# A change to a kernel

A Trainium2 kernel in raw Bass. Each change is traced through the code before it is run; then its result is given, and at the end why.

## The inputs

From the reference program:

~~~python
kernel_name = 'mk_cond_seq_d1_seqx_r4_0b3fc7'
_drawn_inputs = setup_inputs
def setup_inputs(seed: int=0):
    np.random.seed(seed)
    _w = jnp.asarray
    def _rec_inputs():
        import jax
        import jax.numpy as jnp
        _rk = jax.random.key(seed)
        x = -0.0003929 + 0.9999 * jax.random.normal(jax.random.fold_in(_rk, 1), (128, 64, 256), jnp.float32)
        _lenS = 64 - jax.random.randint(jax.random.fold_in(_rk, 7), (128,), 0, max(1, 64 // 4) + 1, jnp.int32)
        _lenS2 = 64 - jax.random.randint(jax.random.fold_in(_rk, 8), (128,), 0, max(1, 64 // 4) + 1, jnp.int32)
        cond_256 = -0.0209273 + 1.04763 * jax.random.normal(jax.random.fold_in(_rk, 11), (128, 64), jnp.float32)
        return (x, cond_256)
    x, cond_256 = _rec_inputs()
    def _L0_cond_setup():
        import jax, jax.numpy as jnp
        import numpy as np
        EPS = 1e-06
        def act_quant(x):
            scale = 127.0 / jnp.clip(jnp.max(jnp.abs(x), axis=-1, keepdims=True), 1e-05, None)
            return jnp.clip(jnp.round(x * scale), -128.0, 127.0) / scale
        def weight_quant(w):
            scale = 1.0 / jnp.clip(jnp.mean(jnp.abs(w)), 1e-05, None)
            return jnp.clip(jnp.round(w * scale), -1.0, 1.0) / scale
        key = jax.random.key(seed)
        k0, k1, k2, k3, k4 = jax.random.split(key, 5)
        B, S, D, FF, C = (4, 1024, 256, 1024, 64)
        return {'x': jax.random.normal(k0, (B, S, D), jnp.float32), 'cond': jax.random.normal(k1, (B, C), jnp.float32), 'norm_w': jax.random.normal(k2, (D, C), jnp.float32) * 0.02, 'up_w': jax.random.normal(k3, (2 * FF, D), jnp.float32) * 0.02, 'down_w': jax.random.normal(k4, (D, FF), jnp.float32) * 0.02}
    _L0_cond_all = _L0_cond_setup()
    _L0_cond_in = {k: v for k, v in _L0_cond_all.items() if k in ('norm_w', 'up_w', 'down_w')}
    del _L0_cond_all
    return {'x': x, 'cond_256': cond_256, 'L0_cond_norm_w': _L0_cond_in['norm_w'], 'L0_cond_up_w': _L0_cond_in['up_w'], 'L0_cond_down_w': _L0_cond_in['down_w']}
def setup_inputs(seed=0):
    import zlib
    import numpy as np
    out = dict(_drawn_inputs(seed))
    spreads = {}
    factors = {'cond_256': 8.0, 'L0_cond_norm_w': 8.0}
    for name, (base, spread) in spreads.items():
        noise = np.random.default_rng([zlib.crc32(name.encode()), seed]).standard_normal(out[name].shape)
        drawn = base * np.exp(spread * noise) if base else spread * noise
        out[name] = jnp.asarray(drawn.astype(out[name].dtype))
    for name, factor in factors.items():
        out[name] = (out[name] * factor).astype(out[name].dtype)
    return out
~~~

## The kernel

This version passes the check below. Parts that the changes do not touch are left out, as marked.

~~~python
import concourse.bass as bass
from concourse import mybir
from contextlib import ExitStack
def cond_bitlinear_ffn(nc: bass.Bass, x, cond_norm, up_wT, down_wT, out):
    fp32, fp16, bf16 = mybir.dt.float32, mybir.dt.float16, mybir.dt.bfloat16
    int16, int32 = mybir.dt.int16, mybir.dt.int32
    ALU, ACT, AX = mybir.AluOpType, mybir.ActivationFunctionType, mybir.AxisListType
    P = 128
    B, S, D = x.shape
    C = cond_norm.shape[0]
    FF = down_wT.shape[0]
    KD = D // P
    NF = FF // P
    NG = 4
# ... lines 15 to 17 left out
    BT = TOK // S
    SP_B = P // BT
    CW = 512
    NJ = FF // CW
    VAL, GATE = 0, 1
    AHEAD = 2
    F32G = 2
    XS, HS, QS, US, HA = 6, 3, 6, 3, 4
    DEQ = 16
# ... lines 27 to 33 stand in the diff
    QMIN = 1e-5
    TINY = 1e-30
    TOP, H_ROOM = 2.0 ** 10, 2.0 ** -2
    EXP_BITS = 0x7F800000
    GRID = 2.0 ** -24
    x_tiles = x.rearrange("b s d -> (b s) d").rearrange("(t p n) d -> t p (n d)", p=P, n=NG)
    out_tiles = out.rearrange("b s d -> (b s) d").rearrange("(t p n) d -> t p (n d)", p=P, n=NG)
    def quantised(g):
        if g < 8:
            return max(0, g - 2)
        return min(G, g - 1 if g < W1 else g)
    def downed(g):
        behind = 5 if g < 10 else 4 if g < W1 else 3 if g < G else 0
        return max(0, min(G, g - behind))
    def paired(g):
        return W0 <= g < W1
    def hcount(g):
        return g + 1 - F32G if g < W0 else W0 - F32G + g - W1 + 1
# ... lines 52 to 57 stand in the diff
    def last_early(place):
        last = NJ * W0 - 1
        return last - (last - place) % US + 1
    scale_dram = nc.dram_tensor("scale_dram", [B, D], fp32).ap()
    ctx = ExitStack()
    with ctx:
        def sb(name, shape, dt):
            return ctx.enter_context(nc.sbuf_tensor(name, shape, dt))
        def pb(name, shape, dt=fp32):
            return ctx.enter_context(nc.psum_tensor(name, shape, dt))
        def sem(name):
            return ctx.enter_context(nc.semaphore(name))
        ident = sb("ident", [P, P], fp32)
        ident_16 = sb("ident_16", [P, P], fp16)
# ... lines 72 to 77 stand in the diff
        scaleT = sb("scaleT", [P, KD, BT], fp32)
        hT32 = sb("hT32", [P, F32G, KD, P], fp32)
        cond_rep = sb("cond_rep", [C, BT, SP_B], fp32)
        scale_nat = sb("scale_nat", [P, D], fp32)
        scale_tok = sb("scale_tok", [P, 2, D], fp32)
        maxima = sb("maxima", [P, 2 + 2 * NJ], fp32)
        top = sb("top", [4, NJ], fp32)
# ... lines 85 to 92 left out
        w_in = sb("w_in", [P, NJ, 2, KD, CW], fp32)
        w_hi = sb("w_hi", [P, NJ, 2, KD, CW], fp16)
        w_lo = sb("w_lo", [P, NJ, 2, KD, CW], fp16)
        wt_hi = sb("wt_hi", [P, NJ, 2, KD, CW], fp16)
        wt_lo = sb("wt_lo", [P, NJ, 2, KD, CW], fp16)
        wj_hi = sb("wj_hi", [P, 3, CW], fp16)
        wj_lo = sb("wj_lo", [P, 3, CW], fp16)
        dw = sb("dw", [P, NF, D], fp32)
        dw_abs = sb("dw_abs", [P, NF, D], bf16)
        dw_int = sb("dw_int", [P, NF, D], int16)
        dw_q = sb("dw_q", [P, NF, D], bf16)
# ... lines 104 to 107 left out
        x_sb = sb("x_sb", [P, XS, NG, D], fp32)
        squares_out = sb("squares_out", [P, 2, NG, D], bf16)
# ... lines 110 to 113 left out
        h = sb("h", [P, 2, D], fp32)
        h_hl = sb("h_hl", [P, 2, 2, D], fp16)
# ... lines 116 to 121 left out
        cross = sb("cross", [P, NJ, CW], fp32)
        val_b = sb("val_b", [P, NJ, CW], fp32)
        hT = sb("hT", [P, HS, 2, KD, P], fp16)
        gel = sb("gel", [P, US + 1, CW], fp32)
        act_h = sb("act_h", [P, HA, NJ, CW], fp32)
# ... lines 127 to 135 left out
        y_out = sb("y_out", [P, 2, NG, D], fp32)
        ps_gate = [pb(f"ps_gate{i}", [P, CW]) for i in range(US)]
        ps_val = [pb(f"ps_val{i}", [P, CW]) for i in range(US)]
        ps_y = [pb(f"ps_y{i}", [P, CW]) for i in range(2)]
        ps_grow = [ps_gate[0], ps_gate[1]]
        ps_cross = [ps_val[0], ps_val[1]]
        ps_first = [ps_gate[2], ps_val[2]]
        u_last = unit(G - 1, NJ - 1)
# ... lines 144 to 153 stand in the diff
        scale_stored = sem("scale_stored")
        scale_loaded = [sem(f"scale_loaded{i}") for i in range(2)]
        hT_loaded = [sem(f"hT_loaded{i}") for i in range(HS)]
        qT_loaded = [sem(f"qT_loaded{i}") for i in range(QS)]
        y_stored = [sem(f"y_stored{i}") for i in range(2)]
        own_loaded = [sem(f"own_loaded{i}") for i in range(2)]
        sums_loaded = [sem(f"sums_loaded{i}") for i in range(2)]
# ... lines 161 to 176 left out
        gate_b_ready = sem("gate_b_ready")
        val_a_ready = sem("val_a_ready")
        one_copied = sem("one_copied")
        cross_copied = sem("cross_copied")
        gelu_a_ready = sem("gelu_a_ready")
        gelu_b_ready = sem("gelu_b_ready")
        u2_crossed = sem("u2_crossed")
# ... lines 184 to 189 stand in the diff
        lo_ready = sem("lo_ready")
        y_summed = sem("y_summed")
        setup_step = sem("setup_step")
        rep_ready = sem("rep_ready")
        scaleT_ready = sem("scaleT_ready")
        hT32_ready = sem("hT32_ready")
        scale_ready = sem("scale_ready")
# ... lines 197 to 228 left out
        xT_turned = sem("xT_turned")
        nat_summed = sem("nat_summed")
        rep_summed = sem("rep_summed")
# ... lines 232 to 239 left out
        def _(sp):
            def load_w(j, s):
                sp.dma_start(w_in[:, j, s, :, :], up_wT[:, j, s, :, :]).then_inc(w_loaded[j][s], 16)
            def load_x(t):
                if t >= XS:
                    sp.wait_ge(y_summed, NG * (t - XS + 1))
                sp.dma_start(x_sb[:, t % XS, :, :].rearrange("p n d -> p (n d)"), x_tiles[t, :, :])\
                    .then_inc(x_loaded[t % XS], 16)
            def load_scale(t):
                if t == 1:
                    sp.wait_ge(scale_stored, 16)
                if t >= 2:
                    last = NG * (t - 1) - 1
                    if paired(last):
                        sp.wait_ge(pair_mul, last - W0 + 1)
                    else:
                        sp.wait_ge(hmul_ready, hcount(last))
                rows = scale_dram[BT * t:BT * (t + 1), :].unsqueeze(1).broadcast_to([BT, SP_B, D])
                sp.dma_start(scale_tok[:, t % 2, :], rows).then_inc(scale_loaded[t % 2], 16)
            def turn_h(g):
                i = hcount(g) - 1
                sp.wait_ge(lo_ready, hcount(g))
                if i >= HS:
                    sp.wait_ge(val_ready, unit(hgroup(i - HS), NJ - 1) + 1)
                sp.dma_start_transpose(out=hT[:, i % HS, :, :, :].rearrange("p s k t -> p (s k) t"),
                                       in_=h_hl[:, g % 2, :, :].rearrange("p s d -> p (s d)"))\
                    .then_inc(hT_loaded[i % HS], 16)
            def turn_own(i):
                sp.wait_ge(own_lo, i + 1)
                if i >= 2:
                    sp.wait_ge(gate_b_ready, NJ * (i - 1))
                sp.dma_start_transpose(out=ownT[:, i % 2, :, :, :].rearrange("p s b t -> p (s b) t"),
                                       in_=own_hl[:, i % 2, :, :, :].rearrange("p s b t -> p (s b t)"))\
                    .then_inc(own_loaded[i % 2], 16)
            def turn_sums(i):
                sp.wait_ge(sums_lo, i + 1)
                if i >= 2:
                    sp.wait_ge(val_a_ready, NJ * (i - 1))
                sp.dma_start_transpose(out=sumsT[:, i % 2, :, :, :].rearrange("p s b t -> p (s b) t"),
                                       in_=sums_hl[:, i % 2, :, :, :].rearrange("p s b t -> p (s b t)"))\
                    .then_inc(sums_loaded[i % 2], 16)
            def turn_q(g):
                sp.wait_ge(q_ready, g + 1)
                if g >= QS:
                    sp.wait_ge(y_ready, g - QS + 1)
                sp.dma_start_transpose(out=qT[:, g % QS, :, :], in_=q_grid[:, g % 2, :])\
                    .then_inc(qT_loaded[g % QS], 16)
            def store(t):
                sp.wait_ge(y_summed, NG * (t + 1))
# ... lines 289 to 295 stand in the diff
            load_w(1, GATE)
            load_w(1, VAL)
            load_x(1)
            sp.wait_ge(scale_ready, 1)
            sp.dma_start(scale_dram, scale_nat[:, :]).then_inc(scale_stored, 16)
            turn_h(2)
            load_scale(1)
            turn_h(3)
            sp.dma_start(dw[:, :, :], down_wT.rearrange("(f p) d -> p f d", p=P)).then_inc(dw_loaded, 16)
# ... lines 305 to 316 left out
            def turn_quantised(g):
                for i in range(quantised(g - 1), min(quantised(g), G - 1)):
# ... lines 319 to 327 left out
            for i in range(NP):
# ... lines 329 to 332 left out
                else:
                    turn_h(W1)
                    turn_h(W1 + 1)
# ... lines 336 to 340 left out
            turn_quantised(W1 - 1)
            for g in range(W1, G + 2):
# ... lines 343 to 346 left out
            for n in range(NG):
                if n < NG - 1:
                    sp.wait_ge(y_summed, NG * (NT - 1) + n + 1)
                else:
                    sp.wait_ge(last_y, 1)
                sp.dma_start(out_tiles[NT - 1, :, n * D:(n + 1) * D], y_out[:, (NT - 1) % 2, n, :])\
                    .then_inc(y_stored[(NT - 1) % 2], 16)
            sp.wait_ge(y_stored[0], 16 * (NT // 2))
            sp.wait_ge(y_stored[1], 16 * (NT // 2 - 1 + NG))
        @block.gpsimd
        def _(pool):
# ... lines 358 to 408 left out
                g, j = W0 + 2 * (p // NJ) + 1, p % NJ
                pool.wait_ge(val_b_ready, p + 1)
                pool.wait_ge(gelu_b_ready, p + 1)
                pool.wait_ge(q_ready, g - HA + 1)
                nc.gpsimd.tensor_tensor(act_h[:, g % HA, j, :], val_b[:, p % 2, :], gel[:, 2 + p % 2, :], ALU.mult)\
                    .then_inc(h_b_ready, 1)
            def weight_sums(j):
# ... lines 416 to 421 stand in the diff
                nc.gpsimd.tensor_tensor(g0, v0, g0, ALU.subtract).then_inc(wt_sum, 1)
                pool.wait_ge(wt_sum, 4 * j + 1)
                nc.gpsimd.tensor_tensor(v0, v1, v0, ALU.subtract).then_inc(wt_sum, 1)
                pool.wait_ge(wt_sum, 4 * j + 2)
                nc.gpsimd.tensor_tensor(v1, v1, g0, ALU.subtract).then_inc(wt_sum, 1)
                pool.wait_ge(wt_sum, 4 * j + 3)
                nc.gpsimd.tensor_tensor(g1, g1, v1, ALU.subtract).then_inc(wt_sum, 1)
            nc.gpsimd.memset(half_neg[:, :], -0.5).then_inc(const_ready, 1)
            nc.gpsimd.memset(eps[:, :], EPS).then_inc(const_ready, 1)
            nc.gpsimd.memset(ident[:, :], 0.0).then_inc(const_ready, 1)
            nc.gpsimd.memset(ones[:, :], 1.0).then_inc(const_ready, 1)
            pool.wait_ge(const_ready, 4)
            nc.gpsimd.affine_select(out=ident[:, :], in_=ident[:, :], compare_op=ALU.not_equal, fill=1.0,
# ... lines 435 to 437 left out
            nc.gpsimd.tensor_copy(ident_16[:, :], ident[:, :]).then_inc(ident16_ready, 1)
# ... lines 439 to 457 left out
            for p in range(NPH):
                i, g = p // NJ, W0 + p
                if p % NJ == 0:
# ... lines 461 to 464 left out
                    elif i + 2 == NP:
                        low_part(W1)
                        low_part(W1 + 1)
# ... lines 468 to 476 left out
            for g in range(W1, G - AHEAD):
                low_part(g + AHEAD)
        @block.scalar
        def _(act):
            def square(t, n):
# ... lines 482 to 487 left out
                return nc.scalar.activation(squares_out[:, t % 2, n, :], x_sb[:, t % XS, n, :], ACT.Square,
                                            scale=D ** -0.5, accum_out=msq[:, t % 2, n:n + 1])
            def high_part(g):
                i = hcount(g) - 1
                act.wait_ge(hmul_ready, hcount(g))
                if i >= 2:
                    act.wait_ge(hT_loaded[(i - 2) % HS], 16 * ((i - 2) // HS + 1))
                nc.scalar.copy(h_hl[:, g % 2, 0, :], h[:, g % 2, :]).then_inc(hi_ready, 1)
            def w_high(j):
                act.wait_ge(recip_ready, 1 + j)
                for s in (GATE, VAL):
                    col = 1 + 2 * j + (s if j == 0 else 0)
                    nc.scalar.activation(w_hi[:, j, s, :, :], w_in[:, j, s, :, :], ACT.Copy,
                                         scale=recip[:, col:col + 1]).then_inc(whi_ready, 1)
            def gelu(g, j):
                u = unit(g, j)
                if g < F32G:
                    act.wait_ge(rms_ready, 1)
                    scale = rms[:, 0, g:g + 1]
                else:
                    scale = comp[:, j, GATE:GATE + 1]
                if g == F32G:
                    act.wait_ge(comp_ready, j + 1)
                if NJ * W0 <= u < NJ * W0 + US:
                    if u % US == 2:
                        act.wait_ge(h_b_ready, NPH - 1)
                    else:
                        act.wait_ge(h_a_ready, NPH - 1 + u % US)
                elif u >= US:
                    act.wait_ge(h_ready, before(u))
                act.wait_ge(gate_ready, u + 1)
                nc.scalar.activation(gel[:, u % US, :], ps_gate[u % US][:, :], ACT.Gelu, scale=scale)\
                    .then_inc(gelu_ready, 1)
# ... lines 521 to 544 left out
            def gelu_a(p):
                act.wait_ge(h_a_ready if p >= 2 else h_ready, p - 1 if p >= 2 else last_early(p % 2))
                act.wait_ge(gate_a_ready, p + 1)
                nc.scalar.activation(gel[:, p % 2, :], ps_first[p % 2][:, :], ACT.Gelu, scale=comp[:, 1, GATE:GATE + 1])\
                    .then_inc(gelu_a_ready, 1)
            def gelu_b(p):
# ... lines 551 to 555 left out
                nc.scalar.activation(gel[:, 2 + p % 2, :], ps_grow[p % 2][:, :], ACT.Gelu, scale=comp[:, 1, GATE:GATE + 1])\
                    .then_inc(gelu_b_ready, 1)
            def quantise_here(g):
                if g == AS_HERE[0]:
                    act.wait_ge(q_ready, g)
                act.wait_ge(qT_loaded[(g - 2) % QS], 16 * ((g - 2) // QS + 1))
                act.wait_ge(trec_ready, g + 1)
                nc.scalar.activation(q_grid[:, g % 2, :], act_h[:, g % HA, :, :].rearrange("p j c -> p (j c)"), ACT.Copy,
                                     scale=trec[:, g % 2:g % 2 + 1]).then_inc(q_ready, 1)
            def weight_sum_high(j, s):
                act.wait_ge(wt_sum, 4 * (j + 1))
                act.wait_ge(recip_ready, 2)
                nc.scalar.activation(wt_hi[:, j, s, :, :], w_in[:, j, s, :, :], ACT.Copy, scale=recip[:, 3:4])\
                    .then_inc(wt_hi_ready, 1)
            def last_take():
                act.wait_ge(last_turned[0], 1)
                nc.scalar.copy(qT_last[:, 0:NF // NJ, :].rearrange("p f t -> p (f t)").bitcast(int16),
                               ps_gate[(u_last + 1) % US][:, :].bitcast(int16)[:, 0:CW]).then_inc(last_qT[0], 1)
            for n in range(F32G):
                nc.scalar.dma_start(x_sb[:, 0, n, :], x_tiles[0, :, n * D:(n + 1) * D]).then_inc(x_first[n], 16)
            act.wait_ge(const_ready, 1)
            nc.scalar.activation(table[:, :], half_neg[:, 0:1], ACT.Gelu).then_inc(table_ready, 1)
            square(0, 0)
            square(0, 1).then_inc(msq_ready, 1)
# ... lines 580 to 594 stand in the diff
                    square(t, n)
                    ins = square(t, n + 1)
# ... lines 597 to 603 stand in the diff
                    own_high(g + AHEAD - W0)
                if g == 3:
                    act.wait_ge(dw_loaded, 16)
                    nc.scalar.activation(dw_abs[:, :, :], dw[:, :, :], ACT.Abs, accum_out=dsum[:, :])\
                        .then_inc(dsum_ready, 1)
                if g == 5:
                    act.wait_ge(drec_ready, 1)
                    nc.scalar.activation(dw_int[:, :, :], dw[:, :, :], ACT.Copy, scale=drec[:, 0:1])\
                        .then_inc(dwint_ready, 1)
                if g == 4:
                    weight_sum_high(0, GATE)
                    weight_sum_high(0, VAL)
                if g in (6, 7):
                    weight_sum_high(1, (GATE, VAL)[g - 6])
# ... lines 618 to 622 left out
                gelu(g, 0)
                for i in range(max(AS_HERE[0], quantised(g - 1)), quantised(g)):
                    quantise_here(i)
            gelu(W0 - 1, 1)
            def one_square(t, n):
                if t < NT:
                    ins = square(t, n)
                    if n == NG - 1:
                        ins.then_inc(msq_ready, 1)
            for p in range(NPH):
# ... lines 633 to 638 left out
                for n in range(quantised(g - 1), quantised(g)):
                    quantise_here(n)
                if p % NJ == 0:
                    if i + 2 < NP:
                        own_high(i + 2)
                    elif i + 2 == NP:
                        high_part(W1)
                else:
                    if i + 2 < NP:
                        sums_high(i + 2)
                    elif i + 2 == NP:
                        high_part(W1 + 1)
                if p == 0:
                    one_square(g // NG + 2, 0)
                one_square((g + 1) // NG + 2, (g + 1) % NG)
            for g in range(W1, G + 1):
                if W1 < g:
                    gelu(g - 1, 1)
                if g + AHEAD < G:
                    high_part(g + AHEAD)
                if g < G:
# ... lines 660 to 665 stand in the diff
            count = [0]
            def chain(ins):
                count[0] += 1
                ins.then_inc(setup_step, 1)
                dve.wait_ge(setup_step, count[0])
            def power_of_two(i, lo, hi):
                n = hi - lo
                dve.wait_ge(row_ready, i + 1)
                chain(nc.vector.tensor_reduce(top[0:n, i:i + 1], ps_chain[0:n, 0:P], AX.X, ALU.max))
# ... lines 675 to 677 left out
                nc.vector.tensor_scalar(top_diag[0:n, i, 0:n], ident[0:n, 0:n], top_pow[0:n, i:i + 1], None, ALU.mult)\
                    .then_inc(top_ready, 1)
            def take_power(i, lo, hi):
                dve.wait_ge(spread_ready, i + 1)
                nc.vector.reciprocal(recip[:, lo:hi], ps_chain[:, P:P + hi - lo]).then_inc(recip_ready, 1)
                chain(nc.vector.tensor_copy(power[:, lo:hi], ps_chain[:, P:P + hi - lo]))
# ... lines 684 to 688 left out
            def joint_weights():
# ... lines 690 to 694 left out
                for part, to in ((w_hi, wj_hi), (w_lo, wj_lo)):
                    nc.vector.tensor_scalar(to[:, 0:2, :], part[:, 0, GATE, :, :], ratio[:, GATE:GATE + 1], None, ALU.mult)\
                        .then_inc(wj_ready, 1)
                    nc.vector.tensor_scalar(to[:, 2, :], part[:, 0, VAL, 1, :], ratio[:, VAL:VAL + 1], None, ALU.mult)\
                        .then_inc(wj_ready, 1)
            def weight_sum_low(j, s):
                dve.wait_ge(wt_hi_ready, 2 * j + (1 if s == GATE else 2))
                nc.vector.scalar_tensor_tensor(wt_lo[:, j, s, :, :], w_in[:, j, s, :, :], recip[:, 3:4],
                                               wt_hi[:, j, s, :, :], ALU.mult, ALU.subtract).then_inc(wt_ready, 1)
            def first_scale():
                dve.wait_ge(scaleT_summed, 1)
                nc.vector.tensor_scalar(scaleT[:, :, :].rearrange("p k b -> p (k b)"), ps_scaleT[:, 0:KD * BT], 1.0, None,
                                        ALU.add).then_inc(scaleT_ready, 1)
                dve.wait_ge(scaleT_ready, 1)
# ... lines 709 to 715 stand in the diff
                dve.wait_ge(nat_summed, 1)
                nc.vector.tensor_scalar(scale_nat[:, :], ps_nat[:, 0:D], 1.0, None, ALU.add).then_inc(scale_ready, 1)
                dve.wait_ge(scale_ready, 1)
                nc.vector.tensor_reduce(maxima[:, 0:1], scale_nat[:, :], AX.X, ALU.max, apply_absolute_value=True)\
                    .then_inc(wmax_ready, 1)
            def scale_first_tile():
                dve.wait_ge(rep_summed, 1)
                nc.vector.tensor_scalar(scale_tok[:, 0, :], ps_rep[:, 0:D], 1.0, None, ALU.add)\
# ... lines 724 to 729 stand in the diff
                if j == 1 and s == VAL:
                    dve.wait_ge(wmax_ready, 5)
                    nc.vector.tensor_reduce(maxima[:, 5:6], maxima[:, 1:5], AX.X, ALU.max).then_inc(wmax_ready, 1)
            def weight_low(j, s):
                col = 1 + 2 * j + (s if j == 0 else 0)
                dve.wait_ge(whi_ready, 2 * j + (1 if s == GATE else 2))
                nc.vector.scalar_tensor_tensor(w_lo[:, j, s, :, :], w_in[:, j, s, :, :], recip[:, col:col + 1],
                                               w_hi[:, j, s, :, :], ALU.mult, ALU.subtract).then_inc(wlo_ready, 1)
# ... lines 738 to 741 left out
            def scale_h(g):
                t, n = g // NG, g % NG
                if n == 0 or g == F32G:
                    dve.wait_ge(rms_s_ready, t + 1)
                    dve.wait_ge(x_loaded[t % XS], 16 * (t // XS + 1))
                    if t == 0:
                        dve.wait_ge(scale0_ready, 1)
                    else:
                        dve.wait_ge(scale_loaded[t % 2], 16 * ((t + 1) // 2 if t % 2 else t // 2))
                if paired(g):
                    i, m = divmod(g - W0, 2)
                    if i >= 2:
                        dve.wait_ge(own_lo, i - 1)
                        dve.wait_ge(pair_sum, 4 * (i - 1))
                    at = KD * (1 - m)
                    nc.vector.scalar_tensor_tensor(own[:, i % 2, at:at + KD, :].rearrange("p k c -> p (k c)"),
                                                   x_sb[:, t % XS, n, :], rms_s[:, t % 2, n:n + 1], scale_tok[:, t % 2, :],
                                                   ALU.mult, ALU.mult).then_inc(pair_mul, 1)
                    return
                if hcount(g) > 2:
                    dve.wait_ge(lo_ready, hcount(g) - 2)
                nc.vector.scalar_tensor_tensor(h[:, g % 2, :], x_sb[:, t % XS, n, :], rms_s[:, t % 2, n:n + 1],
                                               scale_tok[:, t % 2, :], ALU.mult, ALU.mult).then_inc(hmul_ready, 1)
            def combine(g, j):
                u = unit(g, j)
                if g < F32G:
                    dve.wait_ge(rms_ready, 1)
                    scale = rms[:, 0, g:g + 1]
                else:
                    scale = comp[:, j, VAL:VAL + 1]
                if g == F32G:
                    dve.wait_ge(comp_ready, j + 1)
                if g - HA >= AS_HERE[0]:
                    dve.wait_ge(q_ready, g - HA + 1)
                dve.wait_ge(gelu_ready, u + 1)
                dve.wait_ge(val_ready, u + 1)
                nc.vector.scalar_tensor_tensor(act_h[:, g % HA, j, :], ps_val[u % US][:, :], scale, gel[:, u % US, :],
                                               ALU.mult, ALU.mult).then_inc(h_ready, 1)
# ... lines 780 to 797 left out
            def token_scale(g):
# ... lines 799 to 809 left out
                if AS_HERE[0] <= g - 2 < AS_HERE[1]:
# ... lines 811 to 819 left out
            def quantise(g):
                i = g % 2
                dve.wait_ge(trec_ready, g + 1)
                if g >= AS_HERE[1]:
# ... lines 824 to 828 left out
            def quantise_last():
                g = G - 1
                dve.wait_ge(trec_ready, g + 1)
                for j in range(NJ):
                    nc.vector.tensor_scalar(q_last[:, j * CW:(j + 1) * CW], act_h[:, g % HA, j, :], trec[:, g % 2:g % 2 + 1],
                                            127.0 * GRID, ALU.mult, ALU.mult).then_inc(q_half, 1)
            def sum_y(g):
# ... lines 836 to 840 left out
                nc.vector.scalar_tensor_tensor(y_out[:, t % 2, n, :], y_bank(g)[:, 0:D], deq[:, g % DEQ:g % DEQ + 1],
                                               x_sb[:, t % XS, n, :], ALU.mult, ALU.add).then_inc(y_summed, 1)
# ... lines 843 to 845 left out
            def last_part(lo, hi, i):
# ... lines 847 to 849 left out
                nc.vector.scalar_tensor_tensor(act_h[:, (G - 1) % HA, NJ - 1, lo:hi], ps_val[(u + i) % US][:, 0:hi - lo],
                                               comp[:, NJ - 1, VAL:VAL + 1], gel[:, u % US, lo:hi], ALU.mult, ALU.mult)\
# ... lines 852 to 855 left out
            def last_group():
# ... lines 857 to 861 left out
                last_part(0, CW // 2, 0)
                last_part(CW // 2, CW, 1)
# ... lines 864 to 871 left out
                nc.vector.tensor_copy(qT_last[:, NF // NJ:NF, :].rearrange("p f t -> p (f t)").bitcast(int16),
                                      ps_gate[(u_last + 2) % US][:, :].bitcast(int16)[:, 0:CW]).then_inc(last_qT[1], 1)
# ... lines 874 to 878 left out
                nc.vector.scalar_tensor_tensor(y_out[:, (NT - 1) % 2, NG - 1, :], ps_y[g % 2][:, 0:D],
                                               deq[:, g % DEQ:g % DEQ + 1], x_sb[:, (NT - 1) % XS, NG - 1, :],
                                               ALU.mult, ALU.add).then_inc(last_y, 1)
            def down_weight_mean():
                dve.wait_ge(dtotal_ready, 1)
                chain(nc.vector.tensor_scalar(dmean[:, :], ps_y[1][:, 0:1], 1.0 / (D * FF), QMIN, ALU.mult, ALU.max))
                nc.vector.reciprocal(drec[:, :], dmean[:, :]).then_inc(drec_ready, 1)
                nc.vector.tensor_copy(dunit[:, 0:1], dmean[:, :])
                nc.vector.tensor_scalar(dunit[:, 1:2], dmean[:, :], comp[:, 1, GATE:GATE + 1], None, ALU.mult)
                chain(nc.vector.tensor_scalar(dunit[:, 2:3], dmean[:, :], 1.0 / (127.0 * GRID), None, ALU.mult))
            def ternary_down_weights():
# ... lines 890 to 925 stand in the diff
                    token_scale(i)
                    if g >= 4:
                        dequant_scale(i)
                    if not AS_HERE[0] <= i < AS_HERE[1]:
                        quantise(i)
            for g in range(F32G, W0):
                if g + AHEAD < W0:
                    scale_h(g + AHEAD)
                else:
                    scale_h(2 * (g + AHEAD) - W0)
                    scale_h(2 * (g + AHEAD) - W0 + 1)
                combine(g - 1, 1)
# ... lines 938 to 942 left out
                combine(g, 0)
                if g == 5:
                    ternary_down_weights()
                    weight_sum_low(0, GATE)
                if g == 6:
                    weight_sum_low(0, VAL)
                if g == 7:
                    joint_weights()
                if g in (9, 10):
                    weight_sum_low(1, (GATE, VAL)[g - 9])
            combine(W0 - 1, 1)
            for p in range(NPH):
# ... lines 955 to 957 left out
                for n in range(quantised(g - 1), quantised(g)):
# ... lines 959 to 962 left out
                if p % NJ == 0:
                    if i + 2 < NP:
                        scale_h(g + 4)
                        scale_h(g + 5)
                    elif i + 2 == NP:
                        scale_h(W1)
                        scale_h(W1 + 1)
                u3_cross(p)
            h_a(NPH - 1)
            for g in range(W1, G):
                if g + AHEAD < G:
                    scale_h(g + AHEAD)
                if g > W1:
                    combine(g - 1, 1)
                sum_downed(g)
                quantise_step(g)
                combine(g, 0)
            last_group()
        @block.tensor
# ... lines 982 to 988 stand in the diff
                                           cond_sb[:, 0:BT], start=True, stop=True)
# ... lines 990 to 999 stand in the diff
                if i >= 1:
                    pe.wait_ge(recip_ready, i)
                nc.tensor.transpose(ps_chain[0:hi - lo, 0:P], maxima[:, lo:hi], ident[:, :]).then_inc(row_ready, 1)
            def spread(i, lo, hi):
                pe.wait_ge(top_ready, i + 1)
                n = hi - lo
                nc.tensor.matmul(ps_chain[:, P:P + n], ones[0:n, :], top_diag[0:n, i, 0:n], start=True, stop=True)\
# ... lines 1007 to 1012 stand in the diff
            def project(bank, g, j, s):
                parts = hT[:, (hcount(g) - 1) % HS, :, :, :]
                for k in range(KD):
                    nc.tensor.matmul(bank[:, :], parts[:, 0, k, :], w_hi[:, j, s, k, :], start=(k == 0), stop=False)
                    if g == F32G and k == 0:
                        pe.wait_ge(wlo_ready, 2 * j + (1 if s == GATE else 2))
                    nc.tensor.matmul(bank[:, :], parts[:, 0, k, :], w_lo[:, j, s, k, :], start=False, stop=False)
                for k in range(KD):
                    ins = nc.tensor.matmul(bank[:, :], parts[:, 1, k, :], w_hi[:, j, s, k, :], start=False,
                                           stop=(k == KD - 1))
                return ins
# ... lines 1024 to 1032 left out
            def weight(p, s, k):
                if p % NJ == 1:
                    return w_hi[:, 1, s, k, :], w_lo[:, 1, s, k, :]
                n = k if s == GATE else 2
# ... lines 1037 to 1039 left out
            def product_four(p):
                pe.wait_ge(val_b_ready, p + 1)
                product(ps_grow[p % 2], block(p, A22), weight_sum(p, GATE, 1), False).then_inc(gate_b_ready, 1)
            def phase(p):
# ... lines 1044 to 1054 left out
                product(grow, block(p, A11), weight(p, GATE, 0), True).then_inc(one_ready, 1)
# ... lines 1056 to 1061 left out
                product(over, block_sum(p, S1), weight_sum(p, GATE, 0), True).then_inc(cross_ready, 1)
# ... lines 1063 to 1065 left out
                product(grow, block_sum(p, S2), weight_sum(p, VAL, 1), False).then_inc(u2_ready, 1)
                product(one, block(p, A12), weight(p, GATE, 1), False).then_inc(gate_a_ready, 1)
                downs(g)
                pe.wait_ge(u2_crossed, p + 1)
                product(grow, block_sum(p, S3), weight_sum(p, VAL, 0), False).then_inc(u3_ready, 1)
                product(over, block_sum(p, S4), weight(p, VAL, 1), False).then_inc(val_a_ready, 1)
            def half(g, j, s):
                u = unit(g, j)
                if NJ * W0 <= u < NJ * W0 + US:
                    n = u % US
                    if s == GATE:
                        pe.wait_ge(*((gelu_b_ready, NPH - 1 + n) if n < 2 else (gelu_a_ready, NPH - 1)))
                    else:
                        pe.wait_ge(*((h_a_ready, NPH - 1 + n) if n < 2 else (gelu_a_ready, NPH)))
# ... lines 1080 to 1087 stand in the diff
                    if g == F32G:
                        pe.wait_ge(whi_ready, 2 * j + (1 if s == GATE else 2))
                    if j == 0 and s == GATE:
                        i = hcount(g) - 1
                        pe.wait_ge(hT_loaded[i % HS], 16 * (i // HS + 1))
                into = project_f32 if g < F32G else project
                if s == GATE:
                    into(ps_gate[u % US], g, j, s).then_inc(gate_ready, 1)
                else:
                    into(ps_val[u % US], g, j, s).then_inc(val_ready, 1)
            def last_val():
# ... lines 1099 to 1101 left out
                for i in range(2):
                    lo, hi = i * CW // 2, (i + 1) * CW // 2
                    pe.wait_ge(h_ready, before(u + i))
                    bank = ps_val[(u + i) % US]
                    parts = [(left[:, p, k, :], w, k) for p, w in ((0, w_hi), (0, w_lo), (1, w_hi)) for k in range(KD)]
                    for m, (part, w, k) in enumerate(parts):
                        ins = nc.tensor.matmul(bank[:, 0:CW // 2], part, w[:, j, VAL, k, lo:hi], start=(m == 0),
                                               stop=(m == len(parts) - 1))
                    ins.then_inc(last_half, 1)
            def last_turn():
                pe.wait_ge(ident16_ready, 2)
                pe.wait_ge(gelu_ready, unit(G - 1, NJ - 1) + 1)
                for j in range(NJ):
                    pe.wait_ge(q_half, j + 1)
                    bank = ps_gate[(u_last + 1 + j) % US][:, :].bitcast(fp16)
                    for f in range(NF // NJ):
                        c = j * CW + f * P
                        ins = nc.tensor.transpose(bank[:, f * P:(f + 1) * P], q_last[:, c:c + P], ident_16[:, :])
                    ins.then_inc(last_turned[j], 1)
            def last_down():
                g = G - 1
                pe.wait_ge(y_summed, G - 4)
                for f in range(NF):
                    if f % (NF // NJ) == 0:
                        pe.wait_ge(last_qT[f // (NF // NJ)], 1)
                    ins = nc.tensor.matmul(ps_y[g % 2][:, 0:D], qT_last[:, f, :], dw_q[:, f, :], start=(f == 0),
                                           stop=(f == NF - 1))
                ins.then_inc(y_ready, 1)
            def down(g):
# ... lines 1131 to 1133 left out
                    pe.wait_ge(h_ready, unit(G - 1, 0) + 1)
                elif g == G - 2:
                    pe.wait_ge(gelu_ready, unit(G - 1, 1) + 1)
                elif g >= 2:
                    pe.wait_ge(y_summed, g - 1)
                pe.wait_ge(qT_loaded[g % QS], 16 * (g // QS + 1))
                for f in range(NF):
# ... lines 1141 to 1170 stand in the diff
                    if i == G - 2:
                        last_turn()
                    down(i)
            def step(g):
                for j in range(NJ):
                    half(g, j, GATE)
                    if g == W1 and j == 0:
                        product_four(NPH - 1)
                    if g < G - 1 or j < NJ - 1:
                        half(g, j, VAL)
                    else:
                        last_val()
            for g in range(F32G, W0):
                step(g)
                if g == 3:
                    pe.wait_ge(dsum_ready, 1)
                    nc.tensor.matmul(ps_y[1][:, 0:1], ones[:, :], dsum[:, :], start=True, stop=True)\
# ... lines 1188 to 1191 left out
            for g in range(W1, G):
# ... lines 1193 to 1200 left out
def kernel(x, cond_256, L0_cond_norm_w, L0_cond_up_w, L0_cond_down_w):
# ... lines 1202 to 1206 left out
    laid_out = {
        "x": _np.ascontiguousarray(x),
        "cond_norm": _np.ascontiguousarray(_np.concatenate([_np.asarray(cond_256).T, _np.asarray(L0_cond_norm_w).T], 1)),
        "up_wT": chunks_first(_np.ascontiguousarray(L0_cond_up_w)),
# ... lines 1211 to 1218 left out
~~~

## The check

Each version is built for the chip and then run in the instruction-level simulator with its race detector on. The run must end, and the outputs must be finite and agree with the reference within bounds. A version can fail by a data race, a semaphore race, a deadlock, NaN or inf, wrong values, a read of memory that it has not written, or a refusal by the build. The simulator fills memory that was never written with NaN and refuses most reads of bytes that still belong to an earlier tile. The race detector takes semaphore waits and drains, with what follows from them, as order. Queue order serves between TensorE's matmuls and transposes, except in the row-tile case below; on another engine it does not order a compute instruction's write after an earlier compute instruction's read, whatever the distance. It also counts as data races, when nothing orders them, two engines on one PSUM bank and 32-partition quadrant, reads included; two matmuls from different row tiles of one tiling mode into one bank and quadrant; and two Pool instructions in which different Q7 cores both read or both write the same 16 partitions, the cores being counted from each operand's start partition. A wait on an engine's compute instruction covers its earlier compute instructions. Most reads of SBUF or PSUM bytes last written under another tensor's name are refused, padding included.

## Change 1, to the kernel above

~~~diff
--- before.py
+++ after.py
@@ -27,7 +27,7 @@
     W0, W1 = 12, 62
     NP = (W1 - W0) // 2
     NPH = NJ * NP
-    AS_HERE = (2, W1 - 2)
+    AS_HERE = (2, W1)
     A22, A11, A12 = 0, 1, 2
     S1, S2, S3, S4 = 0, 1, 2, 3
     EPS = 1e-6
@@ -52,6 +52,8 @@
     def hgroup(i):
         return i + F32G if i < W0 - F32G else W1 + i - (W0 - F32G)
     def unit(g, j):
+        if g < F32G:
+            return F32G * j + g
         return NJ * g + j if g < W0 else NJ * W0 + NJ * (g - W1) + j
     def before(u):
         return u - US + 1
@@ -72,6 +74,7 @@
         ones = sb("ones", [P, P], fp32)
         half_neg = sb("half_neg", [P, NG], fp32)
         eps = sb("eps", [P, NG], fp32)
+        awake = sb("awake", [P, CW // 2], bf16)
         table = sb("table", [P, 1], fp32)
         cn_sb = sb("cn_sb", [C, B + D], fp32)
         cond_sb, norm_sb = cn_sb[:, 0:B], cn_sb[:, B:B + D]
@@ -144,10 +147,11 @@
         last_bank = {G - 3: ps_val[unit(G - 1, 0) % US], G - 2: ps_gate[unit(G - 1, 1) % US]}
         def y_bank(g):
             return last_bank.get(g, ps_y[g % 2])
-        ps_awake, ps_scaleT, ps_rep = ps_gate[2], ps_val[2], ps_val[2]
-        ps_xT, ps_nat, ps_chain = ps_y[0], ps_y[1], ps_y[1]
+        ps_awake, ps_scaleT, ps_rep = ps_gate[2], ps_val[2], ps_val[1]
+        ps_xT, ps_nat, ps_chain = [ps_y[0], ps_gate[1]], ps_y[1], ps_y[1]
         cond_loaded = sem("cond_loaded")
         w_loaded = [[sem(f"w_loaded{j}{s}") for s in range(2)] for j in range(NJ)]
+        w_first = sem("w_first")
         dw_loaded = sem("dw_loaded")
         x_first = [sem(f"x_first{i}") for i in range(F32G)]
         x_loaded = [sem(f"x_loaded{i}") for i in range(XS)]
@@ -184,6 +188,7 @@
         val_b_ready = sem("val_b_ready")
         h_a_ready = sem("h_a_ready")
         h_b_ready = sem("h_b_ready")
+        awake_ready = sem("awake_ready")
         const_ready = sem("const_ready")
         rms_step = sem("rms_step")
         rms_ready = sem("rms_ready")
@@ -289,7 +294,8 @@
                 sp.dma_start(out_tiles[t, :, :], y_out[:, t % 2, :, :].rearrange("p n d -> p (n d)"))\
                     .then_inc(y_stored[t % 2], 16)
             sp.dma_start(cn_sb[:, :], cond_norm).then_inc(cond_loaded, 16)
-            load_w(0, GATE)
+            sp.dma_start(w_in[:, 0, GATE, 0, :], up_wT[:, 0, GATE, 0, :]).then_inc(w_first, 16)
+            sp.dma_start(w_in[:, 0, GATE, 1, :], up_wT[:, 0, GATE, 1, :]).then_inc(w_loaded[0][GATE], 16)
             load_w(0, VAL)
             sp.dma_start(x_sb[:, 0, F32G:NG, :].rearrange("p n d -> p (n d)"), x_tiles[0, :, F32G * D:NG * D])\
                 .then_inc(x_loaded[0], 16)
@@ -416,6 +422,7 @@
                 pool.wait_ge(wlo_ready, 2 * j + 2)
                 pool.wait_ge(whi_ready, 2 * j + 2)
                 pool.wait_ge(val_ready, NJ * F32G)
+                pool.wait_ge(w_first, 16)
                 for s in (GATE, VAL):
                     pool.wait_ge(w_loaded[j][s], 16)
                 (g0, g1), (v0, v1) = [[w_in[:, j, s, k, :] for k in range(KD)] for s in (GATE, VAL)]
@@ -580,15 +587,16 @@
             square(0, 2)
             square(0, 3).then_inc(msq_ready, 1)
             gelu(0, 0)
-            gelu(0, 1)
+            gelu(1, 0)
             w_high(0)
             high_part(2)
+            high_part(3)
             square(1, 0)
             square(1, 1)
-            gelu(1, 0)
-            high_part(3)
+            gelu(0, 1)
             square(1, 2)
             square(1, 3).then_inc(msq_ready, 1)
+            gelu(1, 1)
             w_high(1)
             def squares(t, n):
                 if 2 <= t < NT:
@@ -597,7 +605,8 @@
                     if n == 2:
                         ins.then_inc(msq_ready, 1)
             for g in range(F32G, W0):
-                gelu(g - 1, 1)
+                if g > F32G:
+                    gelu(g - 1, 1)
                 if g + AHEAD < W0:
                     high_part(g + AHEAD)
                 else:
@@ -660,6 +669,8 @@
                     gelu(g, 0)
                 if g == W1:
                     gelu_b(NPH - 1)
+                for i in range(quantised(g - 1), min(quantised(g), AS_HERE[1])):
+                    quantise_here(i)
             last_take()
         @block.vector
         def _(dve):
@@ -709,7 +720,7 @@
             def take_xT(g):
                 dve.wait_ge(xT_turned, g + 1)
                 nc.vector.tensor_tensor(hT32[:, g, :, :].rearrange("p k (b s) -> p (k b) s", s=SP_B),
-                                        ps_xT[:, 0:D].rearrange("p (c s) -> p c s", s=SP_B),
+                                        ps_xT[g][:, 0:D].rearrange("p (c s) -> p c s", s=SP_B),
                                         scaleT[:, :, :].rearrange("p k b -> p (k b)").unsqueeze(2)
                                         .broadcast_to([P, KD * BT, SP_B]), ALU.mult).then_inc(hT32_ready, 1)
             def scale_max():
@@ -724,6 +735,8 @@
                     .then_inc(scale0_ready, 1)
             def weight_max(j, s):
                 col = 1 + 2 * j + s
+                if j == 0 and s == GATE:
+                    dve.wait_ge(w_first, 16)
                 dve.wait_ge(w_loaded[j][s], 16)
                 nc.vector.tensor_reduce(maxima[:, col:col + 1], w_in[:, j, s, :, :], AX.XY, ALU.max,
                                         apply_absolute_value=True).then_inc(wmax_ready, 1)
@@ -890,36 +903,37 @@
                 dve.wait_ge(dwint_ready, 1)
                 nc.vector.tensor_scalar(dw_q[:, :, :], dw_int[:, :, :], 1.0, -1.0, ALU.min, ALU.max)\
                     .then_inc(dw_ready, 1)
+            nc.vector.memset(awake[:, :], 1.0).then_inc(awake_ready, 1)
             dve.wait_ge(cond_loaded, 16)
             nc.vector.tensor_copy(cond_rep[:, :, :], cond_sb[:, 0:BT].unsqueeze(2).broadcast_to([C, BT, SP_B]))\
                 .then_inc(rep_ready, 1)
             dve.wait_ge(const_ready, 5)
             first_scale()
             take_xT(0)
+            take_xT(1)
             scale_max()
             weight_max(0, GATE)
+            scale_first_tile()
             weight_max(0, VAL)
-            take_xT(1)
-            scale_first_tile()
             power_of_two(0, 0, 3)
-            weight_max(1, GATE)
             take_power(0, 0, 3)
             dve.wait_ge(recip_ready, 1)
             scale_rms()
-            weight_max(1, VAL)
             scale_h(2)
             weight_comp(0)
+            scale_h(3)
             combine(0, 0)
+            weight_max(1, GATE)
+            weight_max(1, VAL)
+            weight_low(0, GATE)
             power_of_two(1, 5, 6)
-            scale_h(3)
-            weight_low(0, GATE)
+            weight_low(0, VAL)
             take_power(1, 3, 4)
-            weight_low(0, VAL)
+            combine(1, 0)
             weight_comp(1)
-            combine(0, 1)
             dve.wait_ge(recip_ready, 2)
             weight_low(1, GATE)
-            combine(1, 0)
+            combine(0, 1)
             weight_low(1, VAL)
             def quantise_step(g):
                 for i in range(quantised(g - 1), quantised(g)):
@@ -982,7 +996,7 @@
         def _(pe):
             def keep_awake(n):
                 for _ in range(n):
-                    nc.tensor.transpose(ps_awake[:, 0:P], ident[:, :], ident[:, :])
+                    nc.tensor.matmul(ps_awake[:, 0:CW // 2], awake[:, 0:P], awake[:, :], start=True, stop=True)
             def first_scale():
                 for k in range(KD):
                     ins = nc.tensor.matmul(ps_scaleT[:, k * BT:(k + 1) * BT], norm_sb[:, k * P:(k + 1) * P],
@@ -990,10 +1004,8 @@
                 ins.then_inc(scaleT_summed, 1)
             def turn_x(g):
                 pe.wait_ge(x_first[g], 16)
-                if g >= 1:
-                    pe.wait_ge(hT32_ready, g)
                 for k in range(KD):
-                    ins = nc.tensor.transpose(ps_xT[:, k * P:(k + 1) * P], x_sb[:, 0, g, k * P:(k + 1) * P], ident[:, :])
+                    ins = nc.tensor.transpose(ps_xT[g][:, k * P:(k + 1) * P], x_sb[:, 0, g, k * P:(k + 1) * P], ident[:, :])
                 ins.then_inc(xT_turned, 1)
             def rows(i, lo, hi, ready):
                 pe.wait_ge(wmax_ready, ready)
@@ -1007,6 +1019,8 @@
                     .then_inc(spread_ready, 1)
             def project_f32(bank, g, j, s):
                 for k in range(KD):
+                    if g == 0:
+                        pe.wait_ge(w_first if j == 0 and s == GATE and k == 0 else w_loaded[j][s], 16)
                     ins = nc.tensor.matmul(bank[:, :], hT32[:, g, k, :], w_in[:, j, s, k, :], start=(k == 0),
                                            stop=(k == KD - 1))
                 return ins
@@ -1080,8 +1094,6 @@
                 elif u >= US:
                     pe.wait_ge(gelu_ready if s == GATE else h_ready, before(u))
                 if g < F32G:
-                    if g == 0:
-                        pe.wait_ge(w_loaded[j][s], 16)
                     if j == 0 and s == GATE:
                         pe.wait_ge(hT32_ready, g + 1)
                 else:
@@ -1141,30 +1153,32 @@
                     ins = nc.tensor.matmul(y_bank(g)[:, 0:D], qT[:, g % QS, f, :], dw_q[:, f, :], start=(f == 0),
                                            stop=(f == NF - 1))
                 ins.then_inc(y_ready, 1)
+            pe.wait_ge(awake_ready, 1)
+            keep_awake(10)
             pe.wait_ge(const_ready, 5)
-            keep_awake(6)
+            turn_x(0)
+            keep_awake(4)
             pe.wait_ge(cond_loaded, 16)
             first_scale()
-            turn_x(0)
+            keep_awake(1)
+            turn_x(1)
+            pe.wait_ge(rep_ready, 1)
+            nc.tensor.matmul(ps_rep[:, 0:D], cond_rep[:, :, :].rearrange("c b s -> c (b s)"), norm_sb,
+                             start=True, stop=True).then_inc(rep_summed, 1)
             nc.tensor.matmul(ps_nat[:, 0:D], cond_sb, norm_sb, start=True, stop=True).then_inc(nat_summed, 1)
             half(0, 0, GATE)
-            turn_x(1)
-            pe.wait_ge(rep_ready, 1)
-            pe.wait_ge(scaleT_ready, 1)
-            nc.tensor.matmul(ps_rep[:, 0:D], cond_rep[:, :, :].rearrange("c b s -> c (b s)"), norm_sb,
-                             start=True, stop=True).then_inc(rep_summed, 1)
             half(0, 0, VAL)
             pe.wait_ge(scale_ready, 1)
             rows(0, 0, 3, 3)
-            half(0, 1, GATE)
+            half(1, 0, GATE)
             spread(0, 0, 3)
-            half(0, 1, VAL)
-            half(1, 0, GATE)
-            rows(1, 5, 6, 6)
             pe.wait_ge(scale0_ready, 1)
             half(1, 0, VAL)
+            half(0, 1, GATE)
+            half(0, 1, VAL)
+            rows(1, 5, 6, 6)
+            half(1, 1, GATE)
             spread(1, 5, 6)
-            half(1, 1, GATE)
             half(1, 1, VAL)
             def downs(g):
                 for i in range(downed(g - 1), min(downed(g), G - 1)):
~~~

### Trace

1. The diff, in order.
- AS_HERE goes from (2, 60) to (2, 62).
- unit() is renumbered for g < 2.
- New SBUF tile awake, [128, 256] bf16.
- ps_rep moves to ps_val[1]. ps_xT becomes [ps_y[0], ps_gate[1]].
- New semaphores w_first and awake_ready. The load of w_in[0, GATE] splits into two DMAs.
- Pool's weight_sums gains a wait on w_first.
- The ACT prologue is reordered. gelu(1, 1) moves there, and a quantise_here loop enters the tail.
- take_xT and weight_max change; the DVE prologue is reordered, with a memset of awake.
- PE: keep_awake becomes a bf16 matmul, turn_x loses its hT32_ready wait, the w_loaded waits move into project_f32, and the prologue is reordered.

2. AS_HERE. G = 8192/128 = 64. Which groups does ACT now quantise? The last phase trip has g = 61: range(quantised(60), quantised(61)) = 59. The tail has g = 62: range(60, min(62, 62)) = 60, 61. At g = 63 the range is (62, 62), and at g = 64 it is (63, 62), both empty. DVE skips 2..9, 60 and 61 through `not AS_HERE[0] <= i < AS_HERE[1]` and quantises 62 at g = 63; quantise_last takes 63. Each group is done once.

3. Can the tail deadlock? ACT at g = 62 runs gelu(62, 0), gelu_b(49), then quantise_here(60). That needs trec_ready 61 from DVE's token_scale(60), and quantise_here(61) needs token_scale(61), whose act_h half comes from Pool's product p = 49. Pool needs val_b_ready 50, gelu_b_ready 50 and q_ready 58. gelu_b(49) precedes the new loop, and q_ready is already 60 from group 59. The wait on qT_loaded for groups 58 and 59 needs SP's turn_q(59), which wants q_ready 60 and y_ready 54; both come from earlier work. DVE reaches combine(62, 0) needing q_ready 59. No cycle.

4. Is trec[g % 2] overwritten while ACT reads it? token_scale(62) now satisfies 2 <= 60 < 62, so the guard covers it (its wait line is left out, but it served 58 and 59); group 63's trec is written in last_group, after DVE's quantise(62). Slots of act_h: 60 and 61 use slots 0 and 1; groups 62 and 63 use 2 and 3, so nothing overwrites them. The handover of q_ready to DVE at group 62 goes through `if g >= AS_HERE[1]:`, whose body is left out; the condition tracks the new bound.

5. unit(). (0,0)=0, (1,0)=1, (0,1)=2, (1,1)=3, and group 2 still starts at 4. US = 3. PE issues halves (0,0), (1,0), (0,1), (1,1); ACT's gelus have the same order. DVE combines (0,0), (1,0), (0,1), then (1,1) at loop g = 2. Semaphore counts match unit + 1 everywhere. `if g > F32G` removes exactly the gelu(1, 1) moved to the prologue. token_scale's wait for h_ready is left out; printed users of unit() follow the renumbering.

6. Slot reuse at unit 3, slot 0. half(1,1,GATE) waits gelu_ready before(3) = 1, half(1,1,VAL) waits h_ready 1, and gelu(1,1) waits h_ready 1, met by combine(0, 0). Unit 4, slot 1, waits for 2, that is gelu(1,0) and combine(1,0). Unit 5 waits for 3, combine(0,1). These hold.

7. Shared banks. turn_x(1) writes ps_gate[1] with the hT32 wait removed: does it meet take_xT(0)? That reads ps_y[0], another bank. The next writer of ps_gate[1] is half(1,0,GATE), behind hT32_ready 2, which take_xT(1) gives. ps_rep in ps_val[1] is read by scale_first_tile; half(1,0,VAL) follows the wait on scale0_ready. ps_scaleT in ps_val[2] is read by DVE before take_xT(0); half(0,1,VAL) follows hT32_ready. The removed scaleT_ready wait protected a bank no longer shared. ps_awake in ps_gate[2] is written only by PE before half(0,1,GATE), and MATMULs complete in program order, as the Trainium skill's TensorE page states.

8. ps_y[1]. The nat matmul is read by scale_max; rows(0) waits scale_ready 1. spread(0) waits top_ready 1, after the reduce. rows(1) waits wmax_ready 6, which is given after take_power(0) and its copy on DVE. The count: scale_max 1, maxima of chunk 0 to 3, of chunk 1 to 5, joint reduce 6. Closed.

9. Split weight load. w_first covers k = 0, w_loaded[0][GATE] covers k = 1. Does any reader miss half of it? PE waits w_first at k = 0 and w_loaded at k = 1; half(1, 0, GATE) follows both. For j = 1 the wait happens in half(0,1). weight_max(0, GATE) waits for both, and ACT's w_high(0) follows through recip_ready. weight_low follows on DVE. Pool waits directly before its overwrite. Each DMA adds 16 to its own semaphore, so full counts mean landed data, as the Trainium skill's DMA page says.

10. Prologue cycles. ACT: gelu(0,0), gelu(1,0) needs PE's half(1,0,GATE) behind rows(0), fed by wmax_ready 3. w_high(0) needs recip_ready 1; DVE gets spread(0) after half(1,0,GATE). high_part(2) and (3) need scale_h(2), (3), both before combine(0,0), and for hcount 2 there is no lo_ready wait. DVE's weight_low(0,GATE) needs whi_ready 1, available. power_of_two(1) needs rows(1), after half(0,1,VAL), which waits on loads only. spread(1) follows half(1,1,GATE), needing gelu_ready 1. weight_low(1,GATE) needs w_high(1) behind gelu(1,1), which needs gate_ready 4 and h_ready 1. Everything advances. wlo_ready order remains 1 to 4. h[:, 1] is first written by scale_h(3), so the move overwrites nothing.

11. awake. DVE memsets all [128, 256] bf16 and PE waits awake_ready 1 before reading [:, 0:128] stationary and 256 moving columns, output 256 fp32 in one bank. Legal operands; the result is unread. Growth is 512 bytes per partition; the total cannot be formed since several allocations are left out. turn_x reads ident only after const_ready 5, and x_first[g] guards its data.

12. Weighing. No fault follows from the printed lines. The riskiest new access is turn_x(1) into ps_gate[1], closed by hT32_ready 2 before half(1,0,GATE); next is ACT's quantisation of 60 and 61, closed by the AS_HERE conditions. What remains is the left-out lines of token_scale and quantise. The forecast is a pass.

Verdict before the run: it passes the check (chance of passing: 85 in 100).

### Result

The version passed the check. It also gave the right result on a Trainium2 chip.

## Why change 1 passed

A near version failed with a data race:

~~~text
PsumBankConflict: PSUM bank conflict (core 0): DVE READ(ps_y0) and the earlier PE WRITE(ps_y0) both use PSUM bank 6, partitions 0-31, and nothing orders them: the earlier instruction is PE instruction #21 and engine DVE is only synchronized with PE instructions through #18.
Prior Instruction I-4085 :  PE Matmult out=[dt.float32@ps_y0_set+384:[[512, 128], [1, 128]]] in=[dt.float32@ident_set:[[128, 128], [1, 128]], dt.float32@x_sb_set+384:[[6144, 128], [1, 128]]] start_tensor_calc=True stop_tensor_calc=True is_transpose=True tile_size=(128, 128) tile_position=(0, 0)  update:S[xT_turned]++1
[cut]
~~~

From that version to this one:

~~~diff
--- before.py
+++ after.py
@@ -149,5 +149,5 @@
             return last_bank.get(g, ps_y[g % 2])
         ps_awake, ps_scaleT, ps_rep = ps_gate[2], ps_val[2], ps_val[1]
-        ps_xT, ps_nat, ps_chain = ps_y[0], ps_y[1], ps_y[1]
+        ps_xT, ps_nat, ps_chain = [ps_y[0], ps_gate[1]], ps_y[1], ps_y[1]
         cond_loaded = sem("cond_loaded")
         w_loaded = [[sem(f"w_loaded{j}{s}") for s in range(2)] for j in range(NJ)]
@@ -721,5 +721,5 @@
                 dve.wait_ge(xT_turned, g + 1)
                 nc.vector.tensor_tensor(hT32[:, g, :, :].rearrange("p k (b s) -> p (k b) s", s=SP_B),
-                                        ps_xT[:, g * D:(g + 1) * D].rearrange("p (c s) -> p c s", s=SP_B),
+                                        ps_xT[g][:, 0:D].rearrange("p (c s) -> p c s", s=SP_B),
                                         scaleT[:, :, :].rearrange("p k b -> p (k b)").unsqueeze(2)
                                         .broadcast_to([P, KD * BT, SP_B]), ALU.mult).then_inc(hT32_ready, 1)
@@ -1006,6 +1006,5 @@
                 pe.wait_ge(x_first[g], 16)
                 for k in range(KD):
-                    c = g * D + k * P
-                    ins = nc.tensor.transpose(ps_xT[:, c:c + P], x_sb[:, 0, g, k * P:(k + 1) * P], ident[:, :])
+                    ins = nc.tensor.transpose(ps_xT[g][:, k * P:(k + 1) * P], x_sb[:, 0, g, k * P:(k + 1) * P], ident[:, :])
                 ins.then_inc(xT_turned, 1)
             def rows(i, lo, hi, ready):
~~~

The riskiest place is `turn_x(1)`, which lost `pe.wait_ge(hT32_ready, g)` and now runs with nothing ordering it against DVE's `take_xT(0)`. It holds because `ps_xT` is now `[ps_y[0], ps_gate[1]]`: the second group's transposes write `ps_gate[1]` while DVE reads `ps_y[0]`. The next PE writer of `ps_gate[1]`, `half(1, 0, GATE)`, first passes `pe.wait_ge(hT32_ready, g + 1)` with value 2, which `take_xT(1)` supplies.

The near version kept both groups in one bank at different columns, `c = g * D + k * P`. Its message names the DVE read of `ps_y0` and PE instruction #21, a transpose writing `ps_y0_set+384`, that is g = 1, k = 1 (256 + 128). DVE was synchronized with PE only through #18. Counted in the PE prologue, #18 is the last matmul of `first_scale` and #20 and #21 are the transposes of `turn_x(1)`, so the read is that of `take_xT(0)`: its wait `xT_turned` 1 covers only the first group's transposes, #11 and #12, while `take_xT(1)` waits for #21. Disjoint columns do not help: the PSUM page of the Trainium skill states that two engines on one bank and 32-partition quadrant collide whatever the address, and the message applies the same rule. In the kernel before the change, the `hT32_ready` wait in `half(0, 0, GATE)`, which then came before `turn_x(1)`, and the removed one in `turn_x(1)` both kept the second group's transposes behind the first read.

The trace in hindsight. Step 7 decided it: it asked whether the transposes of `turn_x(1)` meet `take_xT(0)`, and closed that by "another bank" and by `hT32_ready` 2 before `half(1, 0, GATE)`. Recounted: units 0 to 3, `wmax_ready` 6, `awake` 512 bytes per partition, and the tail's groups 60 and 61 all hold. Steps 3 to 5 rested partly on left-out lines of `token_scale`, `quantise` and the phase loop. The pass settles those doubts for the simulator, and the build settles the SBUF space left open in step 11.

To carry over. When a change removes the wait between a PSUM read on one engine and the next TensorE write, check that the two use different banks or quadrants, not merely different columns, and that the new bank's next writer waits for its reader.
